# A change to a kernel

A Trainium2 kernel in raw Bass. Each change is traced through the code before it is run; then its result is given, and at the end why.

## The inputs

From the reference program:

~~~python
kernel_name = 'mk_gnn_preln_d2_gnn_r8_45eb65'
~~~

The reference program's inputs, by name, type and shape:

~~~text
x: float32 [12500, 64]
src: int32 [200000]
dst: int32 [200000]
edge_attr_64: float32 [200000, 64]
L0_gnn_W1l: float32 [64, 64]
L0_gnn_W1r: float32 [64, 64]
L0_gnn_b1: float32 [64]
L0_gnn_W2l: float32 [64, 64]
L0_gnn_W2r: float32 [64, 64]
L0_gnn_b2: float32 [64]
L1_gnn_W1: float32 [192, 64]
L1_gnn_b1: float32 [64]
L1_gnn_W2: float32 [64, 64]
L1_gnn_b2: float32 [64]
~~~

## The kernel

This version passes the check below. Parts that the changes do not touch are left out, as marked.

~~~python
from contextlib import ExitStack
import concourse.bass as bass
from concourse import mybir
P = 128
N = 12500
E = 200000
D = 64
D1 = D + 1
BT = 30
BE = BT * P
NB = -(-E // BE)
FULL = E // BE
REST = E - FULL * BE
W = P
W_SHIFT = 7
WINDOWS = N // W + 1
ROWS = WINDOWS * W
LAST = N - (WINDOWS - 1) * W
GW = 7
GROUPS = WINDOWS // GW
SW = 2 * W
SW_SHIFT = 8
SRC_WINDOWS = -(-N // SW)
GU = 7
NG = SRC_WINDOWS // GU
SLOTS = SRC_WINDOWS * P
RING_ROWS = SLOTS + BE
NONE = 16384
STEPS = ((0, 2), (2, 4), (4, 6), (6, 7))
FETCHED = 2
ET = 6
ES = BT // ET
SUB = ET * P
REST_P = REST // ET
REST_T = REST - REST_P * ET
LAG = 2
CH = 8
ZC = 1264
PT = 10
PIECES = BT // PT
AT = 9
QUAD = 4
SRC_COLS = -(-SRC_WINDOWS // QUAD) * QUAD
PARTS = 3
# ... lines 45 to 52 stand in the diff
assert 1 << W_SHIFT == W and 1 << SW_SHIFT == SW and SRC_WINDOWS * SW == ROWS
ALU = mybir.AluOpType
ACT = mybir.ActivationFunctionType
AX = mybir.AxisListType.X
# ... lines 57 to 59 left out
U32 = mybir.dt.uint32
# ... lines 61 to 63 left out
class Own:
    def __init__(self, nc, own, name):
        self.nc, self.own, self.name, self.all = nc, own, name, []
    def tmp(self, s, shape, dt=F32):
        return self.own.enter_context(self.nc.sbuf_tensor(f"{self.name}_{s}", shape, dt))
    def psum(self, s, shape, dt=F32):
        return self.own.enter_context(self.nc.psum_tensor(f"{self.name}_{s}", shape, dt))
    def sem(self, s):
        self.all.append(self.own.enter_context(self.nc.semaphore(f"{self.name}_{s}")))
        return self.all[-1]
    def clear(self):
        for sem in self.all:
            self.nc.gpsimd.sem_clear(sem)
    def sems(self, *names):
        return [self.sem(s) for s in names]
# ... lines 79 to 82 left out
def wait_alone(eng, sem, value):
    if not isinstance(value, int):
        value = eng.to_reg(value)
    eng.wait_ge(sem, 1)
    eng.wait_ge(sem, value)
def link(eng, ins, sem, value):
    ins.then_inc(sem, 1)
    eng.wait_ge(sem, value)
MANY = 1 << 20
def in_rings(eng, count, ring, body, rounds=1):
# ... lines 93 to 146 left out
def constants(nc, ctx, k):
    def sb(name, shape, dt=F32):
        return ctx.enter_context(nc.sbuf_tensor(name, shape, dt))
    def dram(name, shape, dt=F32):
        return nc.dram_tensor(name, shape, dt).ap()
    def sem(name):
        return ctx.enter_context(nc.semaphore(name))
# ... lines 154 to 166 left out
    k.edge_attr_w = sb("edge_attr_w", [P, 2, D])
# ... lines 168 to 173 left out
    k.place = sb("place", [P, NB, BT], U16)
# ... lines 175 to 187 left out
    k.sorted, k.early_sorted = dram("sorted_edges", [RB * RING_ROWS, D]), dram("early_sorted", [EARLY * RING_ROWS, D])
    k.early_dst = dram("early_dst", [EARLY, SLOTS], BF16)
    k.early_landed, k.early_scattered = several(EARLY_BUFS, sem, "early_landed"), several(EARLY_BUFS, sem, "early_scattered")
def setup(nc, k, io):
    with ExitStack() as own:
# ... lines 193 to 204 left out
        least, first, offset = (o.tmp(s, [NB, 1], I32) for s in ("least", "first", "offset"))
# ... lines 206 to 211 left out
        half = len(tile_groups)
# ... lines 213 to 224 left out
        def _(sp):
# ... lines 226 to 265 left out
        def _(act):
# ... lines 267 to 277 left out
            def keep_ids(i):
                for g in range(i * half, (i + 1) * half):
                    t0, t1 = tile_groups[g % half]
                    to = (dst_f, src_i)[g // half]
# ... lines 282 to 289 left out
        def _(pool):
# ... lines 291 to 310 left out
        def _(pe):
            pe.wait_ge(masks, 3)
            pe.wait_ge(w_landed, 16 * 11)
            for i in range(4):
                mm = pe.transpose(w_ps[:, i, :], w_rows[:, i, :], k.ident[0:D, 0:D])
            mm.then_inc(w_turned, 1)
            for g in range(2 * half):
# ... lines 318 to 324 left out
                for t in range(t0, t1):
                    mm = pe.transpose(ids_ps[g % 2][:, t - t0, :], ids_f[1 - g // half].rearrange("q (j p t) -> q j t p", j=ES, t=ET)[:, t // ET, t % ET, :],
# ... lines 327 to 329 left out
        def _(dve):
# ... lines 331 to 347 left out
            dve.tensor_scalar(dst, dst, least_f[:, 0:1], 1.0, ALU.subtract, ALU.add).then_inc(relative, 1)
# ... lines 349 to 357 left out
            def keep_weights():
                dve.wait_ge(w_turned, 1)
                dve.tensor_copy(conv_w[:].rearrange("d i c -> d (i c)"), w_ps[:, 0:4, :].rearrange("i s o -> i (s o)")).then_inc(conv_w_kept, 1)
                for to, mask in ((k.ident_b, k.ident), (k.before_b, ones)):
                    dve.tensor_copy(to[:], mask[:])
                dve.tensor_copy(k.iota_b[:], k.iota[:, 0:P])
                dve.tensor_scalar(k.nodes_b[:], k.iota[:], 1.0, None, ALU.add)
            norm_vector(dve, k, norm, part_ready, keep_weights)
            dve.wait_ge(ids_kept, half)
            dve.tensor_copy(k.dst_no, dst_f)
            dve.wait_ge(offset_landed, 32)
            link(dve, dve.tensor_scalar(reach[:], reach_i[:], float(W), float(SW), ALU.add, ALU.min), step, 5)
            to = dst_f.rearrange("p b (j t) -> p (b j) t", j=ES)
            link(dve, dve.tensor_tensor(to, to, wide(reach[:].rearrange("p b j -> p (b j)"), 2, [P, NB * ES, ET]), ALU.is_gt), step, 6)
            dve.wait_ge(ids_kept, 2 * half)
            link(dve, dve.tensor_scalar(window_i[:], src_i[:], SW_SHIFT, None, ALU.arith_shift_right), step, 7)
            dve.scalar_tensor_tensor(k.src_window, dst_f, float(NONE), window_i[:], ALU.mult, ALU.add)
            link(dve, dve.tensor_scalar(src_i[:], src_i[:], SW - 1, None, ALU.bitwise_and), step, 8)
            dve.tensor_scalar(k.src_no, src_i[:], 1, None, ALU.add)
            dve.tensor_scalar(k.shift_to[:], offset_i[:], k.part_no[:, 0:1], None, ALU.add)
class Early:
    def __init__(self, k, rows, index, edge_attr):
        self.k, self.rows, self.index = k, rows, index
# ... lines 381 to 406 stand in the diff
        self.k = k
        self.pairs = [(e, min(e + 2, EARLY)) for e in range(0, EARLY, 2)]
        self.dst_rows = o.tmp("dst_rows", [2 * SRC_WINDOWS, len(self.pairs), P], BF16)
        self.turn_ps = o.psum("turn_ps", [P, 1024], BF16)
        self.index_made, self.turned, self.kept, self.stored = o.sems("index_made", "turned", "kept", "stored")
        own.callback(o.clear)
    def make_index(self, dve):
        k = self.k
        for e in range(EARLY):
            made = dve.tensor_scalar(k.early.index[:, e * BT:(e + 1) * BT], k.place[:, FIRST_EARLY + e, :], float(e * RING_ROWS), None, ALU.add)
        made.then_inc(self.index_made, 1)
    def turn(self, pe):
        for i, (e0, e1) in enumerate(self.pairs):
            of = self.k.slot_dst[:, FIRST_EARLY + e0:FIRST_EARLY + e1, :].rearrange("p e w -> p (e w)")
            mm = pe.transpose(self.turn_ps[0:(e1 - e0) * SRC_WINDOWS, i * P:(i + 1) * P], of, self.k.ident_b[:])
        mm.then_inc(self.turned, 1)
    def keep(self, act):
        act.wait_ge(self.turned, 1)
        for i, (e0, e1) in enumerate(self.pairs):
            rows = slice(0, (e1 - e0) * SRC_WINDOWS)
            kept = act.copy(self.dst_rows[rows, i, :], self.turn_ps[rows, i * P:(i + 1) * P])
# ... lines 428 to 432 left out
def project(nc, k, name, depth, weights, feed, relu, table, keep, steps=False, out=None, resident=False, early=0, tables=False):
    with ExitStack() as own:
# ... lines 435 to 439 left out
        both_w, w_landed = (o.tmp("both_w", [P, 2, cols]), o.sem("w_landed")) if paired else (None, None)
        split = resident or table is not None
        if not resident:
            rows = pair(o.tmp, "rows", [P, GW, PARTS, D], BF16) if split else pair(o.tmp, "rows", [P, GW, D])
        left = pair(o.tmp, "left", [P, GW, D]) if split else (None, None)
        turn_ps, rows_ps = pair(o.psum, "turn_ps", [P, turns if paired else GW + 1, P]), pair(o.psum, "rows_ps", [P, GW + 1, P])
        staged, turned, h_t_ready, product, kept = o.sems("staged", "turned", "h_t_ready", "product", "kept")
        first_ready, second_ready, rows_ready = o.sems("first_ready", "second_ready", "rows_ready") if split else (None, None, None)
# ... lines 448 to 468 left out
        def _(dve):
# ... lines 470 to 498 left out
        def _(pe):
            def turn(g, h, used, n):
# ... lines 501 to 503 left out
                for i in range(turns):
                    of = stage[h][:, 2 * i:2 * i + 2, :].rearrange("p w d -> p (w d)") if paired else stage[h][:, i, :]
                    mm = pe.transpose(turn_ps[h][0:across, i, :], of, k.ident[:])
                mm.then_inc(turned, 1)
            def products(g, h, used, n):
# ... lines 509 to 513 left out
                for i in range(turns):
                    if paired:
                        m = min(2, GW - 2 * i)
                        mm = pe.matmul(rows_ps[h][:, 2 * i:2 * i + m, :], h_t[h][:, i, :], both_w[:, 0:m, :], start=True, stop=True)
                    else:
                        mm = pe.matmul(rows_ps[h][:, i, 0:cols], h_t[h][:, i, :], weights[:], start=True, stop=True)
                mm.then_inc(product, 1)
# ... lines 521 to 524 left out
        def _(act):
# ... lines 526 to 530 left out
            def first_part(g, h, used, n):
# ... lines 532 to 534 left out
                act.copy(rows_of(g, h)[:, :, 0, :], rows_ps[h][:, 0:GW, 0:D]).then_inc(first_ready, 1)
# ... lines 536 to 543 left out
                staggered(act, (turn_back, 1), (second_part, 3), (first_part, 2))
        if early:
            @block.gpsimd
            def _(pool):
# ... lines 548 to 555 stand in the diff
        def _(sp):
            to = windows_of_rows(out[0:(WINDOWS - 1) * W, :] if out is not None else table[0:ROWS, :])
            if paired:
                for part, w in weights:
                    for i in range(2):
                        sp.dma_start(both_w[i * D:(i + 1) * D, i, part], w).then_inc(w_landed, 16)
            if early:
                first = k.early.loaded
                k.early.load(sp, first if first else EARLY_BUFS)
                first = k.early.loaded
            if tables is not None:
                tables.store(sp)
            def body(g, h, used, n):
                sp.wait_ge(rows_ready if split else kept, g + 1)
                if out is not None and isinstance(g, int) and g == last:
                    sp.dma_start(to[:, g * GW:WINDOWS - 1, :], rows[h][:, 0:GW - 1, :]).then_inc(stored[h], 16)
                    sp.dma_start(out[(WINDOWS - 1) * W:N, :], rows[h][0:LAST, GW - 1, :]).then_inc(stored[h], 16)
                else:
                    sp.dma_start(to[:, bass.ds(g * GW, GW), :], rows_of(g, h).rearrange("p w i d -> p w (i d)") if split else rows[h][:]).then_inc(stored[h], 16)
            for g in range(2):
# ... lines 576 to 582 stand in the diff
                    for h in range(2):
                        body(2 * i + h, h, i, MANY)
            for g in (last - 1, last):
                body(g, g % 2, g // 2, MANY)
            if tables is not None:
                sp.wait_ge(tables.stored, 16 * len(tables.pairs))
            for h in range(2):
                sp.wait_ge(stored[h], 16 * (GROUPS // 2) + (16 if out is not None and h == last % 2 else 0))
class Sorting:
    def __init__(self, k, o):
        self.k = k
        self.member, self.planes = o.tmp("member", [P, BT, SRC_COLS], BF16), o.tmp("planes", [P, BT, 2, SRC_COLS], BF16)
        self.number = pair(o.tmp, "number", [P, 3, BT, QUAD], BF16)
        self.earlier, self.tile_rows = o.tmp("earlier", [BT, SRC_WINDOWS], BF16), o.tmp("tile_rows", [BT, BT, P], BF16)
        self.ranks = o.tmp("ranks", [P, BT, SRC_WINDOWS], BF16)
        self.rank, self.rank_quads, self.rank_of = o.tmp("rank", [P, BT]), o.tmp("rank_quads", [P, BT, QUAD], BF16), o.tmp("rank_of", [P, NB, BT], BF16)
# ... lines 599 to 604 left out
        self.numbered, self.member_made, self.planes_made, self.counted, self.earlier_kept, self.ranked, self.ranks_kept, self.chosen_made = o.sems(
            "numbered", "member_made", "planes_made", "counted", "earlier_kept", "ranked", "ranks_kept", "chosen_made")
        self.rank_taken, self.rank_kept, self.rank_spread, self.hot_made, self.scattered, self.slots_taken, self.row_turned, self.row_made = o.sems(
            "rank_taken", "rank_kept", "rank_spread", "slot_hot_made", "scattered", "slots_taken", "row_turned", "row_made")
        self.tables_made, self.row_stored, self.missed_summed, self.step = o.sems("tables_made", "row_stored", "missed_summed", "sort_step")
    def spread_numbers(self, act, c, h, n):
        if n >= 2:
            wait_alone(act, self.planes_made, c - 1)
        act.copy(self.number[h][:].rearrange("p i t q -> p (i t) q"),
                 wide(self.k.numbers[:, bass.ds(c, 1)].rearrange("p c i t -> p (c i t)"), 2, [P, 3 * BT, QUAD])).then_inc(self.numbered, 1)
# ... lines 615 to 629 left out
    def count(self, pe, c, n):
# ... lines 631 to 633 left out
        for t in range(BT):
            mm = pe.matmul(self.count_ps[0:BT, 0:SRC_WINDOWS], self.k.later_tile[:, BT - 1 - t:2 * BT - 1 - t], self.member[:, t, 0:SRC_WINDOWS],
# ... lines 636 to 642 left out
    def prefix(self, pe, c, n, j):
        tiles = range(j * PT, (j + 1) * PT)
# ... lines 645 to 650 left out
        to = self.rank_ps[:, 0:PT * SRC_WINDOWS].rearrange("p (t w) -> p t w", w=SRC_WINDOWS)
        pe.matmul(to, self.k.before_b[:], self.member[:, j * PT:(j + 1) * PT, 0:SRC_WINDOWS], start=True, stop=False, skip_group_check=True)
        for t in tiles:
            mm = pe.matmul(to[:, t - j * PT, :], self.tile_rows[:, t, :], self.earlier[:], start=False, stop=(t == tiles[-1]), skip_group_check=True)
# ... lines 655 to 682 left out
    def scatter(self, pe, c, n, j):
# ... lines 684 to 688 left out
        to = self.slot_ps[:, 0:2 * SRC_WINDOWS].rearrange("p (i w) -> p i w", i=2)
        for t in range(j * PT, (j + 1) * PT):
            mm = pe.matmul(to, self.hot[:, t, :], self.planes[:, t, :, 0:SRC_WINDOWS], start=(t == 0), stop=(t == BT - 1))
# ... lines 692 to 714 left out
    def put_places(self, dve):
        k, n = self.k, NB // 2 + 1
        room = self.hot[:].rearrange("p t n -> p (t n)").bitcast(F32)
        place, no_slot = (room[:, i * n * BT:(i + 1) * n * BT].rearrange("p (b t) -> p b t", t=BT) for i in range(2))
# ... lines 719 to 737 left out
def conv(nc, k, name, sorting):
    with ExitStack() as own:
# ... lines 740 to 752 left out
        rows = several(bufs, o.tmp, "rows", [P, 2, PARTS * D + 2], BF16)
# ... lines 754 to 758 left out
        rows_ps, sums = several(banks, o.psum, "rows_ps", [P, 512]), pair(o.psum, "sums", [P, 512])
        got, index = [o.tmp(f"got{g}", [P, n, PARTS * D + 2], BF16) for g, n in enumerate(fetched)], pair(o.tmp, "index", [P, NG, FETCHED], U32)
        got_landed, done = k.got_landed, 0 if sorting else NB
# ... lines 762 to 770 left out
        begun, hot_t_made, hot_d_made, expanded, copied, reduced, summed, dst_ready, moved, added = o.sems(
# ... lines 772 to 796 left out
        def _(sp):
            def load(b, n):
                if sorting:
                    s.store_row(sp, b)
                    sp.wait_ge(s.row_stored, 16 * (b + 1))
                for g in range(NG):
                    if n >= 1 or g >= since_row[g]:
                        sp.wait_ge(hot_t_made, NG * b + g - since_row[g] + 1)
                    n_cols = (GU - fetched[g]) * P
                    sp.dma_start(slot_row[lane[g]][:, 0:n_cols], k.slot_rows[bass.ds(b, 1), g * GU * P:g * GU * P + n_cols].to_broadcast([P, n_cols])).then_inc(landed[g], 16)
            def clear_early(e):
                to = k.early_sorted[bass.ds(RING_ROWS * e, SLOTS), :].rearrange("(p r) d -> p (r d)", p=P)
# ... lines 809 to 867 left out
        def _(pe):
# ... lines 869 to 880 left out
            def reduce(b, h, n, i):
# ... lines 882 to 890 left out
                for u, row in here:
                    for v in range(2):
                        mm = pe.matmul(sums[h][:, v * wide_cols:(v + 1) * wide_cols], hot_d[home[g]][:, u, v * P:(v + 1) * P], row,
# ... lines 894 to 896 left out
            def move(b, n):
# ... lines 898 to 900 left out
                to = [moved_ps[:, v * cols:(v + 2) * cols] for v in range(2)]
# ... lines 902 to 904 left out
            def first(b, h, n):
# ... lines 906 to 948 left out
        def _(act):
# ... lines 950 to 968 left out
            def first(b, h, n):
# ... lines 970 to 997 left out
        def _(dve):
# ... lines 999 to 1022 left out
            def add(b, n):
# ... lines 1024 to 1035 left out
            def first(b, h, n):
# ... lines 1037 to 1071 left out
            if not sorting:
                link(dve, dve.tensor_copy(nodes_ps[:, 0:SW // 2], k.nodes_b[:].bitcast(F32)), nodes_kept, 1)
                units = k.slot_src[:].rearrange("p b (g u) -> p b g u", u=GU)[:, :, :, GU - FETCHED:GU]
                dve.tensor_tensor(row_of[:], units, wide(k.first_row[:], 1, [P, NB, NG, FETCHED]), ALU.add).then_inc(rows_numbered, 1)
# ... lines 1076 to 1083 left out
        self.item, self.g, self.early, self.index, self.parity, self.ring = item, g, early, index, parity, ring
        self.number = NG * item + g
        self.done = NG * index + g + 1
class Part:
    def __init__(self, b, j, ring, read=None):
        self.b, self.j, self.ring, self.read = b, j, ring, read
        self.q = j if isinstance(b, int) and b == 0 else ES * b + j - (ES - 1)
        self.times = b if j else b + 1
class Slot:
    def __init__(self, part, next_part, group, turned, number=None):
        self.part, self.next_part, self.turned, self.number = part, next_part, turned, number
        self.ahead, self.now, self.one_back, self.two_back, self.before = (group(d) for d in (1, 0, -1, -2, -NG))
def wait_positive(eng, sem, value):
    if not isinstance(value, int) or value > 0:
        eng.wait_ge(sem, value)
def sum_edges(nc, k, edge_attr):
    with ExitStack() as own:
        o = Own(nc, own, "edge")
        acc, sub = k.acc, ET * D
        attr, dst_row, rows = (several(ES, o.tmp, s, shape, dt) for s, shape, dt in (("attr", [P, sub], F32), ("dst_row", [P, ET * P], BF16), ("rows", [P, ET, D], F32)))
        attr_t, hot_b = pair(o.tmp, "attr_t", [P, ET // 2, P]), pair(o.tmp, "hot_b", [P, ET * P], BF16)
        home, home_of_part = (0, 1, 2, 0, 1, 2, 1), (0, 1, 0, 1, 0)
        since = [min(n for n in range(1, NG + 1) if home[g - n] == home[g]) for g in range(NG)]
        since_part = [min(n for n in range(1, ES + 1) if home_of_part[j - n] == home_of_part[j]) for j in range(ES)]
        b_win, index = several(ES, o.tmp, "b_win", [P, PARTS * D], BF16), several(RB, o.tmp, "index", [P, BT], U32)
        edges, slot_row = several(NG, o.tmp, "edges", [P, GU, D]), several(NG, o.tmp, "slot_row", [P, GU * P], BF16)
        hot_t, hot = several(max(home) + 1, o.tmp, "hot_t", [P, 2, GU * P], BF16), several(max(home) + 1, o.tmp, "hot", [P, GU, SW], BF16)
# ... lines 1111 to 1116 stand in the diff
        attr_ps, rows_ps, nodes_ps = o.psum("attr_ps", [P, QUAD, P]), o.psum("rows_ps", [P, CH, D]), o.psum("nodes_ps", [P, 512])
        nodes = nodes_ps[:, 0:SW // 2]
        a_ps, sums = several(max(home) + 1, o.psum, "a_ps", [P, CH, D]), pair(o.psum, "sums", [P, 512])
        attr_landed, dst_landed, b_landed, scattered = (several(ES, o.sem, s) for s in ("attr_landed", "dst_landed", "b_landed", "scattered"))
        edges_landed, row_landed, early_dst_landed = (several(n, o.sem, s) for n, s in ((NG, "edges_landed"), (NG, "row_landed"), (EARLY_ROWS, "early_dst_landed")))
        turned, attr_ready, hot_b_made, product, rows_ready, index_made = o.sems("turned", "attr_ready", "hot_b_made", "product", "rows_ready", "index_made")
        split, a_first, a_second, src_ready, rest_landed, nodes_kept = o.sems("split", "a_first", "a_second", "src_ready", "rest_landed", "nodes_kept")
# ... lines 1124 to 1130 stand in the diff
            item, g = at // NG, at % NG
            if item < 0 or item >= NB:
                return None
            if item < AHEAD:
                index = max(item - 1, 0)
                return Group(item, g, item == 0, index, item % 2, index)
# ... lines 1137 to 1144 left out
        def round_part(i, p):
            n, j = p // ES, p % ES
# ... lines 1147 to 1149 left out
        def in_turn(eng, slot):
            taken = {-NG: (0, 0)}
            taken.update({1 - NG + j: (1, j) for j in range(ES)})
# ... lines 1153 to 1171 left out
        def _(sp):
# ... lines 1173 to 1175 left out
            def load(part):
                b, j = part.b, part.j
                again = not isinstance(b, int) or b >= 2 or b == 1 and j == 0
                at = NB - 1 if isinstance(b, int) and b == 0 else b - 1
                before = Part(b - 1, j, None)
                if again:
                    sp.wait_ge(turned, before.q + 1)
                if isinstance(b, int) and b == 0:
                    sp.dma_start(attr[j][REST_P:REST_P + 1, 0:REST_T * D], rest).then_inc(rest_landed, 16)
                    sp.dma_start(attr[j][most:REST_P, :], last[most:REST_P, :]).then_inc(rest_landed, 16)
                    sp.wait_ge(rest_landed, 32)
                    sp.dma_start(attr[j][0:most, :], last[0:most, :]).then_inc(attr_landed[j], 16)
                else:
                    sp.dma_start(attr[j][:], edge_attr[0:FULL * BE, :].rearrange("(p t) d -> p (t d)", t=ET)[bass.ds((ES * at + j) * P, P), :]).then_inc(attr_landed[j], 16)
                if again:
                    sp.wait_ge(product, before.q + 1)
                least = sp.value_load(k.block_row[0:1, bass.ds(ES * at + (NB + j), 1)], min_val=0, max_val=N)
                sp.dma_start(b_win[j][:], k.b_table[bass.ds(least, P), :]).then_inc(b_landed[j], 16)
                if again:
                    sp.wait_ge(hot_b_made, before.q + 1)
                sp.dma_start(dst_row[j][:], k.dst_rows[bass.ds(at, 1), j * ET * P:(j + 1) * ET * P].to_broadcast([P, ET * P])).then_inc(dst_landed[j], 16)
            def early_row(e, g):
                sp.dma_start(early_dst[g % EARLY_ROWS][:], k.early_dst[bass.ds(e, 1), g * GU * P:(g + 1) * GU * P].to_broadcast([P, GU * P])).then_inc(early_dst_landed[g % EARLY_ROWS], 16)
            def take(group, before):
                g, item = group.g, group.item
                if g == 0 and not group.early:
                    both = [16 * ET * (group.index + 1), 16 * ET * group.index]
                    if not isinstance(group.index, int):
                        both = [sp.to_reg(v) for v in both]
# ... lines 1205 to 1210 stand in the diff
                sp.dma_start(slot_row[g][:], k.slot_rows[bass.ds(block_of(group), 1), g * GU * P:(g + 1) * GU * P].to_broadcast([P, GU * P])).then_inc(row_landed[g], 16)
                if before is None and g >= NG - 2:
                    sp.wait_ge(split, 2 * GROUPS)
                if before is not None:
                    sp.wait_ge(early_turned if before.early else totaled, before.done)
                if group.early:
                    of = k.early_sorted[bass.ds(RING_ROWS * group.index, SLOTS), :]
                else:
                    of = k.sorted[group.ring * RING_ROWS:group.ring * RING_ROWS + SLOTS, :]
                sp.dma_start(edges[g][:], of.rearrange("(i w) d -> i w d", w=SRC_WINDOWS)[:, g * GU:(g + 1) * GU, :]).then_inc(edges_landed[g], 16)
                if group.early and g < EARLY_ROWS:
                    early_row(group.index, g)
                if before is not None and before.early and g + EARLY_ROWS < NG:
                    sp.wait_ge(early_hot_made, before.done)
                    early_row(before.index, g + EARLY_ROWS)
                if group.early and g == 0:
# ... lines 1227 to 1232 stand in the diff
                    take(s.now, s.before)
            in_turn(sp, slot)
# ... lines 1235 to 1240 stand in the diff
                if j == 0:
                    wait_alone(pool, index_made, b + 1)
                    if s.part.read is not None:
                        for g in range(NG):
                            pool.wait_ge(edges_landed[g], 16 * (s.part.read + 1))
                wait_alone(pool, rows_ready, s.part.q + 1)
                used = REST_P + 1 if isinstance(b, int) and b == 0 else P
                for t in range(ET):
# ... lines 1249 to 1254 stand in the diff
        def _(pe):
            pe.sem_inc(expanded, NG)
            pe.sem_inc(summed, 2 * NG)
            def turn(part, now):
                pe.wait_ge(attr_landed[part.j], 16 * part.times)
                wait_positive(pe, attr_ready, part.q)
                if now is not None and now.early:
                    pe.wait_ge(early_ready, now.done)
                for i in range(ET // 2):
                    mm = pe.transpose(attr_ps[:, i, :], attr[part.j][:, i * P:(i + 1) * P], k.ident[:])
                mm.then_inc(turned, 1)
            def products(part):
                q, j = part.q, part.j
# ... lines 1268 to 1275 stand in the diff
                    for i in range(PARTS):
                        mm = pe.matmul(rows_ps[:, t, :], hot_b[to][:, t * P:(t + 1) * P], b_win[j][:, i * D:(i + 1) * D],
                                       start=False, stop=(t == ET - 1 and i == PARTS - 1), skip_group_check=True)
                mm.then_inc(product, 1)
            def early_turn(group, part):
                pe.wait_ge(edges_landed[group.g], 16 * (group.item + 1))
                pe.wait_ge(attr_ready, part.q + 1)
                wait_positive(pe, early_ready, group.done - 1)
                for i in range(QUAD):
                    u = min(2 * i, GU - 2)
                    mm = pe.transpose(attr_ps[:, i, :], edges[group.g][:, u:u + 2, :].rearrange("p u d -> p (u d)"), k.ident[:])
                mm.then_inc(early_turned, 1)
            def expand(group):
                g, at = group.g, home[group.g]
                pe.wait_ge(hot_t_made, group.number + 1 + NG)
# ... lines 1291 to 1311 stand in the diff
                pe.wait_ge(third_made, group.number + 1 + NG + 1)
                for w in range(2 * GU):
                    u, v, half = w // 2, w % 2, w // GU
                    if w % GU == 0:
                        pe.wait_ge(added, 2 * group.number + half + 2)
                    to = sums[half][:, (w % GU) * D1:(w % GU + 1) * D1]
                    for i in range(PARTS):
                        n = D1 if i == 0 else D
                        mm = pe.matmul(to[:, 0:n], hot[at][:, u, v * P:(v + 1) * P], parts[at][:, u, i, 0:n], start=(i == 0), stop=(i == PARTS - 1), skip_group_check=True)
                    if w % GU == GU - 1:
                        mm.then_inc(summed, 1)
            def slot(s):
# ... lines 1324 to 1329 left out
                if s.two_back is not None:
                    sum_up(s.two_back)
                if s.ahead is not None and s.ahead.early:
# ... lines 1333 to 1339 left out
        def _(act):
            def turned_back(part):
                act.wait_ge(turned, part.q + 1)
                wait_positive(act, product, part.q + 1 - since_part[part.j])
                act.copy(attr_t[home_of_part[part.j]][:], attr_ps[:, 0:ET // 2, :]).then_inc(attr_ready, 1)
# ... lines 1345 to 1350 stand in the diff
                wait_alone(act, third_made, group.number + 1)
                act.copy(src_of[group.parity][:], wide(k.slot_src[:, bass.ds(block_of(group), 1), :].rearrange("p b w -> p (b w)"), 2, [P, SRC_WINDOWS, QUAD])).then_inc(src_ready, 1)
            def first_part(group):
                g, at = group.g, home[group.g]
                if group.early:
                    act.wait_ge(expanded, group.number + 1 + NG)
                else:
                    act.wait_ge(totaled, group.done)
                act.wait_ge(summed, 2 * (group.number + 1 - since[g] + NG))
                act.activation(parts[at][:, :, 0, 0:D], a_ps[at][:, 0:GU, :], ACT.Relu).then_inc(first_made, 1)
            def second_part(group):
                at = home[group.g]
                act.wait_ge(left_made, group.number + 1)
                act.copy(parts[at][:, :, 1, 0:D], a_ps[at][:, 0:GU, :]).then_inc(second_made, 1)
# ... lines 1365 to 1368 left out
            def other_half(group):
                g, at = group.g, home[group.g]
                act.wait_ge(distant, group.number + 1)
                act.wait_ge(expanded, group.number + 1 - since[g] + NG)
# ... lines 1373 to 1380 stand in the diff
                act.copy(k.parts[:, part, 0, :], own_a[:, part, :]).then_inc(a_first, 1)
            def split_second(i):
                part = slice(i * GW, (i + 1) * GW)
                act.wait_ge(split, 2 * i + 1)
                act.copy(k.parts[:, part, 1, :], left[i % 2][:]).then_inc(a_second, 1)
            def slot(s):
# ... lines 1387 to 1408 left out
                if s.ahead is not None:
                    other_half(s.ahead)
                    if s.ahead.early:
# ... lines 1412 to 1416 left out
            first_part(final)
            second_part(final)
        @block.vector
# ... lines 1420 to 1425 stand in the diff
            dve.sem_inc(hot_t_made, NG)
            dve.sem_inc(third_made, NG + 1)
            dve.sem_inc(added, 2)
# ... lines 1429 to 1433 left out
            def make_index(part):
                b = part.b
                at = NB - 1 if isinstance(b, int) and b == 0 else b - 1
                if not isinstance(b, int):
                    for s in range(ES):
                        dve.wait_ge(scattered[s], 16 * ET * Part(b - 3, s, None).times)
                dve.tensor_scalar(index[part.ring][:], k.place[:, bass.ds(at, 1), :].rearrange("p b t -> p (b t)"), float(part.ring * RING_ROWS), None, ALU.add).then_inc(index_made, 1)
            def split_rest(i):
                part = slice(i * GW, (i + 1) * GW)
# ... lines 1443 to 1446 left out
            def make_hot_t(group):
                g, at = group.g, home[group.g]
                dve.wait_ge(row_landed[g], 16 * (group.item + 1))
                dve.wait_ge(expanded, group.number + 1 - since[g] + NG)
                dve.tensor_scalar(hot_t[at][:, 0, :], slot_row[g][:], k.node_of[:, 0:1], None, ALU.is_equal).then_inc(hot_t_made, 1)
            def make_early_hot(group):
# ... lines 1453 to 1460 stand in the diff
            def add_edges(group):
                g, at = group.g, home[group.g]
                dve.wait_ge(edges_landed[g], 16 * (group.item + 1))
                dve.wait_ge(expanded, group.number + 1 + NG)
                dve.tensor_tensor(a_ps[at][:, 0:GU, :], a_ps[at][:, 0:GU, :], edges[g][:], ALU.add).then_inc(totaled, 1)
            def rest_of_first(group):
                at = home[group.g]
                dve.wait_ge(first_made, group.number + 1)
                dve.scalar_tensor_tensor(a_ps[at][:, 0:GU, :], a_ps[at][:, 0:GU, :], 0.0, parts[at][:, :, 0, 0:D], ALU.max, ALU.subtract).then_inc(left_made, 1)
# ... lines 1470 to 1475 left out
            def third_part(group):
                at = home[group.g]
                dve.wait_ge(second_made, group.number + 1)
                dve.tensor_tensor(parts[at][:, :, 2, 0:D], a_ps[at][:, 0:GU, :], parts[at][:, :, 1, 0:D], ALU.subtract).then_inc(third_made, 1)
            def add_sums(group):
                g = group.g
                for half in range(2):
                    part = acc[:, (2 * g + half) * GU:(2 * g + half + 1) * GU, :]
                    dve.wait_ge(summed, 2 * (group.number + NG) + half + 1)
                    dve.wait_ge(added, 2 * group.number + half + 2)
                    dve.tensor_tensor(part, part, sums[half][:, 0:GU * D1].rearrange("p (w d) -> p w d", d=D1), ALU.add).then_inc(added, 1)
            def slot(s):
# ... lines 1488 to 1493 left out
                if s.next_part is not None:
                    make_hot_b(s.next_part)
                if s.one_back is not None:
# ... lines 1497 to 1506 stand in the diff
                    j = s.number + NG
                    for i in (2 * j, 2 * j + 1):
                        split_rest(i)
                if s.number == -1:
                    dve.wait_ge(split, 2 * GROUPS)
# ... lines 1512 to 1519 left out
            for at in (NG * NB - 2, NG * NB - 1):
                add_sums(group_at(at))
def add_missed(nc, k, name, io, table, cols, edges):
    with ExitStack() as own:
        o = Own(nc, own, name)
        half, per_bank = SRC_WINDOWS, GU
        src_i, dst_i, key = (o.tmp(s, [P, BT], I32) for s in ("src_i", "dst_i", "key"))
        row_no, other_no, attr_no = (o.tmp(s, [P, BT], U32) for s in ("row_no", "other_no", "attr_no"))
        real, missed, key_window, key_node = (o.tmp(s, [P, BT]) for s in ("real", "missed", "key_window", "key_node"))
        edge_no, block_start = o.tmp("edge_no", [P, BT]), o.tmp("block_start", [P, NB])
        got, other, attr = o.tmp("got", [P, PARTS, D], BF16), o.tmp("other", [P, PARTS, D], BF16), o.tmp("attr", [P, P])
        attr_t, rest, row = o.tmp("attr_t", [D, P]), o.tmp("rest", [P, D]), o.tmp("row", [P, D1])
# ... lines 1532 to 1534 left out
        table_stored, tables_made, ids_landed, ids_taken, index_made = o.sems("table_stored", "tables_made", "ids_landed", "ids_taken", "index_made")
        got_landed, other_landed, attr_landed = k.missed_landed[name]
        rows_taken = o.sem("rows_taken")
        turned, attr_ready, attr_product, spread_made, product, cleared, added, counted, step = o.sems(
# ... lines 1539 to 1545 left out
        def _(sp):
# ... lines 1547 to 1555 left out
        def _(pool):
# ... lines 1557 to 1571 left out
        def _(pe):
            with missing(pe):
                with pe.Fori(0, 2) as part:
                    wait_alone(pe, cleared, part + 1)
                    with pe.Fori(0, NB) as b:
                        for t in range(BT):
# ... lines 1578 to 1584 left out
                            for i, bank in enumerate(banks):
                                mm = pe.matmul(bank[:, 0:per_bank * cols], hot_node[:], spread[:, i * per_bank:(i + 1) * per_bank, :].rearrange("p w d -> p (w d)"),
# ... lines 1587 to 1589 left out
        def _(dve):
            with missing(dve):
# ... lines 1592 to 1596 left out
                with dve.Fori(0, 2) as part:
# ... lines 1598 to 1600 left out
                    with dve.Fori(0, NB) as b:
                        number = part * NB + b
                        done = number * (6 + per_tile * BT)
# ... lines 1604 to 1639 left out
                    for i, bank in enumerate(banks):
                        to = k.acc[:, bass.ds(part * half + i * per_bank, per_bank), 0:cols]
# ... lines 1642 to 1646 left out
def second_norm(nc, k, acc):
    with ExitStack() as own:
# ... lines 1649 to 1652 left out
        def _(dve):
# ... lines 1654 to 1658 left out
        def _(pool):
# ... lines 1660 to 1665 left out
        def _(sp):
            k.early.load(sp, k.early.loaded + AFTER)
        @block.scalar
        def _(act):
# ... lines 1670 to 1672 left out
def program(nc, io, out):
    k = Core()
    shape = [P, GW, D]
    with ExitStack() as ctx:
# ... lines 1677 to 1691 left out
        def keep_out(dve, part, g, rows, step):
            link(dve, dve.tensor_tensor(rows[:], part, wide(k.inv_count[:, group(g)], 2, shape), ALU.mult), step, g + 1)
            return dve.tensor_tensor(rows[:], rows[:], k.x[:, group(g), :], ALU.add)
        with ExitStack() as own:
            k.own = own.enter_context(nc.sbuf_tensor("own_part", [P, WINDOWS, D], F32))
            k.numbers = own.enter_context(nc.sbuf_tensor("numbers", [P, NB, 3, BT], BF16))
            k.src_window, k.src_no, k.dst_no = (k.numbers[:, :, i, :] for i in range(3))
            with nc.sbuf_tensor("centred", [P, WINDOWS, D], F32) as k.centred:
                setup(nc, k, io)
                project(nc, k, "conv1_in", D, [(slice(0, 2 * D), k.conv_w[0])], feed_norm, False, k.parts_table, keep_own(k.conv_b[0]), resident=True)
            conv(nc, k, "conv1", True)
            add_missed(nc, k, "missed1", io, k.parts_table, D1, False)
            rows = [own.enter_context(nc.sbuf_tensor(f"early_rows{i}", [P, ET, D], F32)) for i in range(EARLY_BUFS)]
            index = own.enter_context(nc.sbuf_tensor("early_index", [P, EARLY * BT], U32))
            k.early = Early(k, rows, index, io["edge_attr_64"])
            project(nc, k, "conv2_in", D, [(slice(0, 2 * D), k.conv_w[1])], feed_mean, True, k.parts_table, keep_x, steps=True, resident=True, early=BETWEEN, tables=True)
            conv(nc, k, "conv2", False)
            add_missed(nc, k, "missed2", io, k.parts_table, D, False)
            with nc.sbuf_tensor("centred2", [P, WINDOWS, D], F32) as k.centred:
# ... lines 1711 to 1717 stand in the diff
INS = ["x", "src", "dst", "edge_attr_64", "L0_gnn_W1l", "L0_gnn_W1r", "L0_gnn_b1", "L0_gnn_W2l", "L0_gnn_W2r", "L0_gnn_b2",
       "L1_gnn_W1", "L1_gnn_b1", "L1_gnn_W2", "L1_gnn_b2"]
def kernel(**inputs):
    import numpy as np
# ... lines 1722 to 1734 left out
~~~

## The check

Each version is built for the chip and then run in the instruction-level simulator with its race detector on. The run must end, and the outputs must be finite and agree with the reference within bounds. A version can fail by a data race, a semaphore race, a deadlock, NaN or inf, wrong values, a read of memory that it has not written, or a refusal by the build. The simulator fills memory that was never written with NaN and refuses most reads of bytes that still belong to an earlier tile.

## Change 1, to the kernel above

~~~diff
--- before.py
+++ after.py
@@ -45,8 +45,9 @@
 EPS = 1e-5
 EARLY, ROUND, ROUNDS, AHEAD, STARTED, EARLY_AT = 7, 7, 6, 3, 4, 2
 NORMAL, FIRST_EARLY, RB = NB - EARLY, FULL - EARLY, ROUND
-EARLY_BUFS, BETWEEN, AFTER = 4, 9, 3
+EARLY_BUFS, BETWEEN, AFTER = 4, 5, 3
 ZE = 112
+EARLY_LAST = EARLY * ES - (ES - 1)
 EARLY_ROWS = 3
 assert GROUPS * GW == WINDOWS and NG * GU == SRC_WINDOWS and PIECES * PT == BT and NB == FULL + 1 and NB % 2 == 1 and REST <= SUB
 assert AHEAD + (ROUND + 1) * ROUNDS + 2 == NB and STARTED + ROUND * ROUNDS == NORMAL and EARLY == ROUNDS + 1 and AHEAD == EARLY_AT + 1
@@ -381,26 +382,28 @@
         self.attr = edge_attr[0:FULL * BE, :].rearrange("(p t) d -> p t d", t=ET)
         self.loaded, self.tiles = 0, 0
     def load(self, eng, upto):
-        while self.loaded < min(upto, EARLY * ES):
-            c, r = self.loaded, self.loaded % EARLY_BUFS
-            if c >= EARLY_BUFS:
-                eng.wait_ge(self.k.early_scattered[r], 16 * ET * (c // EARLY_BUFS))
-            at = (ES * FIRST_EARLY + c) * P
-            eng.dma_start(self.rows[r][:], self.attr[at:at + P]).then_inc(self.k.early_landed[r], 16)
+        while self.loaded < min(upto, EARLY_LAST):
+            if self.loaded >= EARLY_BUFS:
+                self.wait_chunk(eng, self.loaded - EARLY_BUFS)
+            self.load_to(eng, self.loaded, self.rows[self.loaded % EARLY_BUFS])
             self.loaded += 1
+    def load_to(self, eng, c, rows):
+        at = (ES * FIRST_EARLY + c) * P
+        eng.dma_start(rows[:], self.attr[at:at + P]).then_inc(self.k.early_landed[c % EARLY_BUFS], 16)
+    def wait_chunk(self, eng, c):
+        eng.wait_ge(self.k.early_scattered[c % EARLY_BUFS], 16 * ET * (c // EARLY_BUFS + 1))
+    def send(self, pool, c, t, rows, index):
+        if t == 0:
+            pool.wait_ge(self.k.early_landed[c % EARLY_BUFS], 16 * (c // EARLY_BUFS + 1))
+        pool.indirect_dma_start(self.k.early_sorted, bass.IndirectOffsetOnAxis(ap=index, axis=0),
+                                rows[:, t, :], None).then_inc(self.k.early_scattered[c % EARLY_BUFS], 16)
     def scatter(self, pool, tiles):
-        for _ in range(tiles):
-            at = self.tiles
-            c, t = at // ET, at % ET
-            r = c % EARLY_BUFS
-            if t == 0:
-                pool.wait_ge(self.k.early_landed[r], 16 * (c // EARLY_BUFS + 1))
-            pool.indirect_dma_start(self.k.early_sorted, bass.IndirectOffsetOnAxis(ap=self.index[:, at:at + 1], axis=0),
-                                    self.rows[r][:, t, :], None).then_inc(self.k.early_scattered[r], 16)
-            self.tiles += 1
-    def wait_all(self, pool):
+        for at in range(self.tiles, min(self.tiles + tiles, EARLY_LAST * ET)):
+            self.send(pool, at // ET, at % ET, self.rows[at // ET % EARLY_BUFS], self.index[:, at:at + 1])
+            self.tiles = at + 1
+    def wait_all(self, pool, chunks):
         for r in range(EARLY_BUFS):
-            pool.wait_ge(self.k.early_scattered[r], 16 * ET * len(range(r, EARLY * ES, EARLY_BUFS)))
+            self.wait_chunk(pool, max(c for c in range(chunks) if c % EARLY_BUFS == r))
 class EarlyTables:
     def __init__(self, nc, own, k):
         o = Own(nc, own, "early")
@@ -548,8 +551,8 @@
                 if tables is not None:
                     pool.wait_ge(tables.index_made, 1)
                 k.early.scatter(pool, early * ET - k.early.tiles)
-                if early == EARLY * ES:
-                    k.early.wait_all(pool)
+                if early == EARLY_LAST:
+                    k.early.wait_all(pool, EARLY_LAST)
         if stored is None:
             return
         @block.sync
@@ -576,7 +579,7 @@
                 body(g, g, 0, g)
             if early:
                 for g in range(2, last - 1):
-                    k.early.load(sp, first + (g - 1) * GROUPS // (GROUPS - 1) * 3 // 4)
+                    k.early.load(sp, first + (g - 1) * 3 // 4)
                     body(g, g % 2, g // 2, MANY)
             else:
                 with sp.Fori(1, GROUPS // 2 - 1) as i:
@@ -1111,6 +1114,7 @@
         parts = several(max(home) + 1, o.tmp, "parts", [P, GU, PARTS, D1], BF16)
         src_of = pair(o.tmp, "src_of", [P, SRC_WINDOWS, QUAD], BF16)
         distance, minus_node, one = o.tmp("distance", [P, GU * P], BF16), o.tmp("minus_node", [P, 1]), o.tmp("one", [P, 1])
+        late_index, late_made = o.tmp("late_index", [P, BT - ET], U32), o.sem("late_made")
         left = edges[NG - 2:NG]
         early_t, early_hot = o.tmp("early_t", [P, QUAD, P]), o.tmp("early_hot", [P, 2, GU * P], BF16)
         early_dst, early_b = several(EARLY_ROWS, o.tmp, "early_dst", [P, GU * P], BF16), o.tmp("early_b", [P, 2, PARTS * D], BF16)
@@ -1124,7 +1128,8 @@
         hot_t_made, expanded, totaled, first_made, left_made, second_made, third_made, summed, added = o.sems(
             "hot_t_made", "expanded", "totaled", "first_made", "left_made", "second_made", "third_made", "summed", "added")
         scalars_made, distant, other_made = o.sems("scalars_made", "distant", "other_made")
-        early_turned, early_ready, early_hot_made, early_b_landed = o.sems("early_turned", "early_ready", "early_hot_made", "early_b_landed")
+        early_turned, early_ready, early_used, early_hot_made, early_hot_used, early_b_landed = o.sems(
+            "early_turned", "early_ready", "early_used", "early_hot_made", "early_hot_used", "early_b_landed")
         block = own.enter_context(nc.Block())
         own_a = acc[:].rearrange("p w d -> p (w d)")[:, 0:WINDOWS * D].rearrange("p (w d) -> p w d", d=D)
         def group_at(at):
@@ -1205,6 +1210,8 @@
                     for s in range(ES):
                         wait_positive(sp, scattered[s], both[min(s, 1)])
                 if g == 0 and group.early and not isinstance(item, int):
+                    for j in range(1, ES):
+                        k.early.wait_chunk(sp, EARLY * ES - ES + j)
                     sp.wait_ge(expanded, NG * (item - 3) + 2 * NG)
                 sp.wait_ge(hot_t_made, group.number + 1)
                 sp.wait_ge(other_made, group.number + 1)
@@ -1227,6 +1234,9 @@
                     least = sp.value_load(k.block_row[0:1, bass.ds(group.index + ((1 + ES) * NB + FIRST_EARLY), 1)], min_val=0, max_val=N)
                     sp.dma_start(early_b[:], k.b_table[bass.ds(least, SW), :].rearrange("(v p) d -> p v d", v=2)).then_inc(early_b_landed, 16)
             def slot(s):
+                if s.number == 1 - NG:
+                    for j in range(1, ES):
+                        k.early.load_to(sp, EARLY * ES - ES + j, rows[j])
                 if s.part is not None:
                     load(s.part)
                 if s.now is not None:
@@ -1235,6 +1245,11 @@
         @block.gpsimd
         def _(pool):
             def slot(s):
+                if s.number == 1 - NG:
+                    pool.wait_ge(late_made, 1)
+                    for j in range(1, ES):
+                        for t in range(ET):
+                            k.early.send(pool, EARLY * ES - ES + j, t, rows[j], late_index[:, (j - 1) * ET + t:(j - 1) * ET + t + 1])
                 if s.part is None:
                     return
                 b, j = s.part.b, s.part.j
@@ -1249,6 +1264,7 @@
                     at = j * ET + t
                     pool.indirect_dma_start(k.sorted, bass.IndirectOffsetOnAxis(ap=index[s.part.ring][0:used, at:at + 1], axis=0), rows[j][0:used, t, :], None).then_inc(scattered[j], 16)
             in_turn(pool, slot)
+            k.early.wait_all(pool, EARLY * ES)
             for s in range(ES):
                 pool.wait_ge(scattered[s], 16 * ET * Part(NORMAL - 1, s, None).times)
         @block.tensor
@@ -1268,8 +1284,8 @@
                 to = home_of_part[j]
                 pe.wait_ge(attr_ready, q + 1)
                 wait_positive(pe, rows_ready, q)
-                for t in range(ET):
-                    pe.matmul(rows_ps[:, t, :], attr_t[to][:, t // 2, :], k.edge_attr_w[:, t % 2, :], start=(t == 0), stop=False, skip_group_check=True)
+                for i in range(ET // 2):
+                    pe.matmul(rows_ps[:, 2 * i:2 * i + 2, :], attr_t[to][:, i, :], k.edge_attr_w[:], start=(i == 0), stop=False, skip_group_check=True)
                 pe.wait_ge(hot_b_made, q + 1)
                 pe.wait_ge(b_landed[j], 16 * part.times)
                 for t in range(ET):
@@ -1291,21 +1307,25 @@
                 pe.wait_ge(other_made, group.number + 1 + NG)
                 pe.wait_ge(third_made, group.number + 1 - since[g] + NG + 1)
                 if group.early:
+                    pe.wait_ge(early_ready, group.done)
+                    for i in range(QUAD):
+                        units, half = (slice(2 * i, 2 * i + 2), slice(0, 2)) if i < QUAD - 1 else (slice(GU - 1, GU), slice(1, 2))
+                        mm = pe.matmul(a_ps[at][:, units, :], early_t[:, i, :], k.edge_attr_w[:, half, :], start=(i == 0), stop=False, skip_group_check=True)
+                    mm.then_inc(early_used, 1)
                     if g == 0:
                         pe.wait_ge(early_b_landed, 16 * (group.index + 1))
                     pe.wait_ge(early_hot_made, group.done)
-                    pe.wait_ge(early_ready, group.done)
+                    for u in range(GU):
+                        for v in range(2):
+                            for i in range(PARTS):
+                                mm = pe.matmul(a_ps[at][:, u, :], early_hot[:, v, u * P:(u + 1) * P], early_b[:, v, i * D:(i + 1) * D], start=False, stop=False, skip_group_check=True)
+                    mm.then_inc(early_hot_used, 1)
                 for u in range(GU):
                     for v in range(2):
                         for i in range(PARTS):
+                            first = v == 0 and i == 0 and not group.early
                             mm = pe.matmul(a_ps[at][:, u, :], hot_t[at][:, v, u * P:(u + 1) * P], k.parts[:, 2 * (GU * g + u) + v, i, :],
-                                           start=(v == 0 and i == 0), stop=(not group.early and v == 1 and i == PARTS - 1))
-                    if group.early:
-                        for v in range(2):
-                            for i in range(PARTS):
-                                pe.matmul(a_ps[at][:, u, :], early_hot[:, v, u * P:(u + 1) * P], early_b[:, v, i * D:(i + 1) * D], start=False, stop=False)
-                        half = u % 2 if u < GU - 1 else 1
-                        mm = pe.matmul(a_ps[at][:, u, :], early_t[:, u // 2, :], k.edge_attr_w[:, half, :], start=False, stop=True)
+                                           start=first, stop=(v == 1 and i == PARTS - 1), skip_group_check=group.early)
                 mm.then_inc(expanded, 1)
             def sum_up(group):
                 at = home[group.g]
@@ -1345,6 +1365,8 @@
             def rest(part):
                 b, j = part.b, part.j
                 act.wait_ge(product, part.q + 1)
+                if isinstance(b, int) and b == 1 and j:
+                    k.early.wait_chunk(act, EARLY * ES - ES + j)
                 wait_positive(act, scattered[j], 16 * ET * (part.times - 1))
                 act.copy(rows[j][:], rows_ps[:, 0:ET, :]).then_inc(rows_ready, 1)
             def take_src(group):
@@ -1373,8 +1395,7 @@
                 act.activation(hot_t[at][:, 1, :], distance[:], ACT.Relu, bias=one[:], scale=-1.0).then_inc(other_made, 1)
             def early_back(group):
                 act.wait_ge(early_turned, group.done)
-                if group.g:
-                    act.wait_ge(expanded, group.number + NG)
+                wait_positive(act, early_used, group.done - 1)
                 act.copy(early_t[:], attr_ps[:]).then_inc(early_ready, 1)
             def split_first(i):
                 part = slice(i * GW, (i + 1) * GW)
@@ -1420,6 +1441,7 @@
         def _(dve):
             dve.tensor_scalar(minus_node[:], k.node_of[:, 1:2], -1.0, None, ALU.mult).then_inc(scalars_made, 1)
             dve.memset(one[:], 1.0).then_inc(scalars_made, 1)
+            dve.tensor_scalar(late_index[:], k.place[:, FIRST_EARLY + EARLY - 1, ET:BT], float((EARLY - 1) * RING_ROWS), None, ALU.add).then_inc(late_made, 1)
             for p in parts:
                 dve.memset(p[:], 1.0)
             link(dve, dve.tensor_copy(nodes, k.nodes_b[:].bitcast(F32)), nodes_kept, 1)
@@ -1453,8 +1475,7 @@
                 g = group.g
                 r = g % EARLY_ROWS
                 dve.wait_ge(early_dst_landed[r], 16 * (len(range(r, NG, EARLY_ROWS)) * group.index + g // EARLY_ROWS + 1))
-                if g:
-                    dve.wait_ge(expanded, group.number + NG)
+                wait_positive(dve, early_hot_used, group.done - 1)
                 for v in range(2):
                     made = dve.tensor_scalar(early_hot[:, v, :], early_dst[r][:], k.node_of[:, v:v + 1], None, ALU.is_equal)
                 made.then_inc(early_hot_made, 1)
@@ -1497,10 +1518,10 @@
                     rest_of_first(s.one_back)
                     make_hot(s.one_back)
                     third_part(s.one_back)
+                if s.two_back is not None:
+                    add_sums(s.two_back)
                 if s.now is not None and not s.now.early:
                     add_edges(s.now)
-                if s.two_back is not None:
-                    add_sums(s.two_back)
                 if s.ahead is not None and s.now is not None and s.ahead.early:
                     make_early_hot(s.ahead)
                 if s.number is not None and s.number < 0:
@@ -1711,7 +1732,7 @@
                 second_norm(nc, k, acc)
                 k.own = acc[:].rearrange("p w d -> p (w d)")[:, 0:WINDOWS * D].rearrange("p (w d) -> p w d", d=D)
                 project(nc, k, "edge_in", D, [(slice((1 - i) * D, (2 - i) * D), io["L1_gnn_W1"][i * D:(i + 1) * D, :]) for i in range(2)], feed_norm, False, k.b_table, keep_own(k.edge_b1),
-                        early=EARLY * ES)
+                        early=EARLY_LAST)
         sum_edges(nc, k, io["edge_attr_64"])
         add_missed(nc, k, "missed3", io, k.parts_table, D1, True)
         project(nc, k, "edge_out", D1, k.edge_out, feed_sums, False, None, keep_out, steps=True, out=out)
~~~

### Trace

1. The hunks in order:
 - Constants: `BETWEEN` 9 to 5; `EARLY_LAST = 35 - 4 = 31`.
 - `Early`: `load`, `load_to`, `wait_chunk`, `send`, `scatter`, `wait_all` reworked over `early_landed` and `early_scattered` (4 each).
 - `project` pool: `wait_all` when `early == EARLY_LAST`. `project` sp: the load pace in the group loop.
 - `sum_edges` tiles: `late_index` [P, 24] U32, `late_made`, `early_used`, `early_hot_used`.
 - sp: waits for chunks 31..34 before an early item; late loads into `rows[1..4]`. Pool: late scatters and a closing `wait_all`.
 - PE: `rows_ps` products two tiles wide; the early terms go first into `a_ps`.
 - act: a wait in `rest`, and `early_used` in `early_back`. DVE: `late_index`, `early_hot_used`, and `add_sums` moved before `add_edges`.
 - `program`: the `edge_in` call takes `early=EARLY_LAST`.

2. Numbers. `BE` = 3840, `NB` = 53, `FULL` = 52, `WINDOWS` = 98, `GROUPS` = 14, `ES` = 5, `ET` = 6, `EARLY_BUFS` = 4. One chunk is 6 indirect DMAs, so it adds 96 to `early_scattered[c % 4]`. `wait_chunk(c)` asks for `16 * ET * (c // 4 + 1)`: chunk 0 asks 96, chunk 5 asks 192 on semaphore 1, chunk 31 asks 768 on semaphore 3, chunk 34 asks 864 on semaphore 2. Chunks 3, 7, ..., 31 are eight and 2, 6, ..., 34 are nine, so the thresholds are exact.

3. `wait_all(pool, 31)` picks chunks 28, 29, 30 and 27 for r = 0..3, which are the last of each residue. `wait_all(pool, 35)` picks 32, 33, 34 and 31. Both are met exactly when all chunks are scattered.

4. `conv2_in` under `BETWEEN = 5`. `k.early` is created just before it, so `loaded` and `tiles` are 0. The pool block is `k.early.scatter(pool, early * ET - k.early.tiles)`, that is 30 tiles. The range is `range(0, min(30, 186))`, so chunks 0..4 are scattered, and the branch `early == EARLY_LAST` is not taken. The pool then ends its part of this block.

5. The sp side of the same block. `first` is 0, so `load(sp, 4)` loads chunks 0..3 without a wait, and `first = k.early.loaded` becomes 4. The printed `sp.Fori(1, GROUPS // 2 - 1)` covers g = 2..11 and is followed by `(last - 1, last)`, so `last` is 13 and `range(2, last - 1)` is 2..11. The bound is `first + (g - 1) * 3 // 4`:
 - g = 2: 4 + 0 = 4, no load.
 - g = 3: 5, chunk 4, which waits for chunk 0.
 - g = 4: 6, chunk 5, waits for chunk 1.
 - g = 5: 7, chunk 6, waits for chunk 2.
 - g = 6: 4 + 15 // 4 = 7, none.
 - g = 7: 8, chunk 7, waits for chunk 3.
 - g = 8: 9, chunk 8, waits for chunk 4.
 - g = 9: 4 + 24 // 4 = 10, chunk 9, waits for chunk 5.
 - g = 11: 4 + 30 // 4 = 11, chunk 10, waits for chunk 6.

6. Does anything scatter chunk 5 by then? Chunk 9 calls `self.wait_chunk(eng, self.loaded - EARLY_BUFS)` with 5, so sp waits for `early_scattered[1] >= 192`. In this block the pool scatters only chunk 1 on that semaphore, since 1 is the only c in 0..4 with c % 4 == 1. The value stops at 96. sp stands at g = 9 and never stores group 9, nor the rest of the table.

7. Did the old pace have the same shape? `(g - 1) * GROUPS // (GROUPS - 1) * 3 // 4` at g = 11 is 140 // 13 = 10, then 30 // 4 = 7, again 11. For g - 1 from 1 to 10 the factor 14 // 13 changes nothing, so the new pace equals the old. With `BETWEEN = 9` the pool scattered chunks 0..8, and chunk 10 needed only chunk 6. The pace needs seven scattered chunks; five are now given. The pace hunk therefore does not offset the new constant.

8. Could a later phase supply chunk 5? In `edge_in` sp adds at most 7 loads and `second_norm` adds 3, so the passing code must load further chunks in lines left out, perhaps in `conv2`. Those belong to later blocks. `conv2` reads `k.parts_table`, whose stores sp has not finished, and the project's own sp program must also reach its `stored` waits before its tensors are released. A pool instruction of a later phase cannot sensibly be counted on here; within `project` the whole pool and sp code is printed, and no other scatter is in it. Nor can old counts help: the 96 comes from chunk 1 alone, as `Early` is first used here.

9. Late chunks in `sum_edges`. Part (0, 0) uses `rows[0]`, and parts (1, j) are first in `rows[1..4]`. sp loads chunk 30 + j into `rows[j]` at slot -6; the pool waits `late_made` and `early_landed`; act waits `wait_chunk(30 + j)` before its copy for b == 1 and j > 0. That orders the DMA read before the overwrite. `late_index` reads `k.place[:, 51, 6:30]`, 24 columns, and the pool's column `(j - 1) * 6 + t` ends at 23. The closing pool wait and the sp waits before a non-integer early item cover the four chunks.

10. `rows_ps` products: N is 128 over two tiles, with `k.edge_attr_w` [P, 2, D] as one moving operand; old halves were `t % 2`, the same values. The three matmuls fill six tiles of one 2 KiB bank and only the first has `start`. The Trainium skill's PSUM page says that flag clears the bank's bits and later writes overwrite where the bit is clear, so the sums hold.

11. Early terms in `expand`: pairs 0-1, 2-3, 4-5 use both halves, and unit 6 uses half 1 of the transposed pair (5, 6), since `u = min(2 * i, GU - 2)` is 5 at i = 3. The first has `start`, later ones do not, `hot_t` terms included because `first` has `not group.early`. `early_used` and `early_hot_used` are incremented after the last readers of `early_t` and `early_hot`, and each writer waits for `done - 1`. These close.

12. The `add_sums` move: `summed` for the two-back group comes from `sum_up(s.two_back)`, and `add_edges` waits `expanded` of the present group. PE's slot is partly left out, so its order cannot be fully replayed, but no cycle shows in the printed lines.

13. Weighing. The late chunks and the reordered accumulation close on their waits. The fault met first is in `conv2_in`: sp at g = 9 waits for 192 on `early_scattered[1]`, which the pool's 30 tiles raise only to 96. This holds on every schedule. The forecast is a hang.

Verdict before the run: it deadlocks (chance of passing: 6 in 100).

### Result

The version deadlocked.

~~~text
DeadlockException: Deadlock detected!
simulate(): machine quiescent with 5 timeline(s) still parked — deadlock:
  Core 0: DVE waits for PL, PL waits for DVE.
  The program has branches, so an instruction said to be still to come may never run.
  Core 0: DVE is stuck at I-7375 (EventSemaphore, just before kernel.py:1003): barrier_Pool_Activation_PE_DVE_SP_release (Sem97) is 0 and must be >= 1. PL I-7380 (EventSemaphore, just before kernel.py:77) would add 4, but comes 1 instruction after I-7379, where PL is stuck; 7 more instructions would add to it.
  Core 0: PL is stuck at I-7379 (EventSemaphore, just before kernel.py:77): barrier_Pool_Activation_PE_DVE_SP_gather (Sem96) is 3 and must be >= 4. DVE I-13695 (Drain, just before kernel.py:1565) would add 1, but comes 284 instructions after I-7375, where DVE is stuck; 28 more instructions would add to it.
  Core 0: PE is stuck at I-7373 (EventSemaphore, just before kernel.py:881): barrier_Pool_Activation_PE_DVE_SP_release (Sem97) is 0 and must be >= 1. PL I-7380 (EventSemaphore, just before kernel.py:77) would add 4, but comes 1 instruction after I-7379, where PL is stuck; 7 more instructions would add to it.
  Core 0: SP is stuck at I-7349 (DMACopy, kernel.py:392): early_scattered1 (Sem121) is 96 and must be >= 192. PL I-8322 (DMACopy, kernel.py:398) would add 16, but comes 99 instructions after I-7379, where PL is stuck; 47 more instructions would add to it.
  ... the rest is left out
~~~

## Trying a fix

Steps 5 and 6 found this: SP at kernel.py:392, the load of chunk 9, is held by the `wait_chunk` for chunk 5, `early_scattered1` 96 of 192. `BETWEEN = 5` is at fault. Restoring 9 supplies chunks 5 to 8; slowing the loads instead would change what later phases inherit.

~~~diff
--- before.py
+++ after.py
@@ -46,5 +46,5 @@
 EARLY, ROUND, ROUNDS, AHEAD, STARTED, EARLY_AT = 7, 7, 6, 3, 4, 2
 NORMAL, FIRST_EARLY, RB = NB - EARLY, FULL - EARLY, ROUND
-EARLY_BUFS, BETWEEN, AFTER = 4, 5, 3
+EARLY_BUFS, BETWEEN, AFTER = 4, 9, 3
 ZE = 112
 EARLY_LAST = EARLY * ES - (ES - 1)
~~~

With nine chunks scattered, loads 9 and 10 find chunks 5 and 6 done, and later phases begin from the passing version's totals of 11 loaded and 9 scattered, now capped at 31. The late chunks, wider products and new accumulation order stay. The main risk is a fault in `sum_edges` that the hang hid, most likely in the slot order behind the moved `add_sums`, where the lines of PE are partly left out. Chance of passing: 80 in 100.

The patched version passed the check.

The run confirms that nine scattered chunks let `conv2_in` end and that the rest of change 1 passes with them; the patched version was not run on a chip. The patch cures the fault. It gives up one part of the change, the smaller `BETWEEN`, though 7 would meet this block's waits by the count. A lower load bound in sp's group loop is another place. `BETWEEN` = 7 was not tested in these tries.

## Why change 1 failed

The rule comes from the code: by the end of a block, the chunks loaded so far may exceed the chunks that the pool has scattered so far, earlier blocks included, by at most `EARLY_BUFS`. The old pace was identical and reached 11 loaded chunks, so it needed seven scattered; `BETWEEN` = 9 gave nine, two to spare. A chip would hang too (not run), since no engine can raise that semaphore before the barrier.

The trace in hindsight. Steps 5 and 6 decided it, and both hold, as does step 7 on the unchanged pace. Step 8 rested partly on left-out lines for the later loads and on a judgement that no later phase could help; the message settles that, as I-8322 lies behind the barrier. Step 12 also rested on left-out PE lines. The patched version keeps the late chunks, the reordered accumulation and the moved `add_sums`, so those doubts close for the check.

To carry over. When the amount that one engine drains within a block is reduced, recount how many chunks the loading engine will have requested by the barrier that ends the block: that count may exceed the number of chunks drained before the barrier by no more than the number of buffers.
